# A change to a kernel

A Trainium2 kernel in raw Bass. Each change is traced through the code before it is run; then its result is given, and at the end why.

## The inputs

The reference program's inputs, by name, type and shape:

~~~text
x: float32 [128, 32, 512]
cond_128: float32 [128, 128]
fside_S_0: float32 [32]
L0_cond_weight: float32 [32, 8, 9]
L0_cond_c_weight: float32 [32, 128]
L0_ffn_base_W: float32 [512, 512]
L0_ffn_base_b: float32 [512]
L0_ffn_router_W: float32 [15, 512]
L0_ffn_router_b: float32 [15]
L0_ffn_A: float32 [8, 16, 512]
L0_ffn_B: float32 [8, 512, 16]
L0_ffn_expert_map: int32 [15]
~~~

## The kernel

This version passes the check below. Parts that the changes do not touch are left out, as marked.

~~~python
from contextlib import ExitStack
import concourse.bass as bass
from concourse import mybir
F32 = mybir.dt.float32
BF16 = mybir.dt.bfloat16
F32R = mybir.dt.float32r
I32 = mybir.dt.int32
ALU = mybir.AluOpType
ACT = mybir.ActivationFunctionType
AX_X = mybir.AxisListType.X
P = 128
N, C, L = 128, 32, 512
TAPS, GROUPS, PAD = 9, 4, 4
E, R = 8, 16
ROUTES = 2 * E - 1
TOP = E
LORA_SCALE = 32.0 / 16.0
LOWEST = -3.0e38
CG = C // GROUPS
BP = P // CG
Q = P // CG
TILES = N * C // P
BLK = L // BP
BLKI = BLK + 1
MK = BLK // 2
EDGE = P // 2
START = 4
RUNS = BP // 4
HR = E * R
FRONT = HR + ROUTES + 1
WIDE = FRONT + L
BANK = 512
HALF = L // 2
XRING = 4
URING = 4
UNROLL = 4
WARM_UP, WARM_BETWEEN = 9, 3
W_OWN, W_REACH = (0, 2, 4, 6), (1, 3, 5, 7)
W_SUM, W_QUARTERS = (8, 9, 11, 12), (10, 13)
W_ALL = 14
W_PIECES = (slice(0, 2), slice(2, 4), slice(4, 8), slice(8, 11), slice(11, 14))
def build(nc, x_first, x_units, x_edges, x_rows, conv_w, cond, wide_w, up_w, biases, expert_map, out):
    ctx = ExitStack()
    with ctx:
        def sb(name, shape, dt=F32):
            return ctx.enter_context(nc.sbuf_tensor(name, shape, dt))
        def pb(name, shape):
            return ctx.enter_context(nc.psum_tensor(name, shape, F32))
        def sem(name):
            return ctx.enter_context(nc.semaphore(name))
        conv_sb = sb("conv_sb", [P, W_ALL, P])
        conv_hi = sb("conv_hi", [P, W_ALL, P], F32R)
        conv_lo = sb("conv_lo", [P, W_ALL, P], F32R)
        cond_in_sb = sb("cond_in_sb", [P, N + C + GROUPS])
        cond_t_sb = cond_in_sb[:, 0:N]
        cond_w_in_sb = cond_in_sb[:, N:N + C].rearrange("p (g o) -> p g o", g=GROUPS)
        conv_b_sb = cond_in_sb[:, N + C:]
        cond_w_sb = sb("cond_w_sb", [P, GROUPS, BP, CG])
        cond_sb = sb("cond_sb", [P, GROUPS, N])
        wide_sb = sb("wide_sb", [P, RUNS, WIDE])
        wide_hi = sb("wide_hi", [P, RUNS, WIDE], F32R)
        wide_lo = sb("wide_lo", [P, RUNS, WIDE], F32R)
        biases_sb = sb("biases_sb", [P, L + ROUTES])
        base_b_sb = biases_sb[:, 0:L]
        router_b_sb = biases_sb[:, L:]
        up_sb = sb("up_sb", [P, L])
        up_hi = sb("up_hi", [P, L], F32R)
        up_lo = sb("up_lo", [P, L], F32R)
        map_i = sb("map_i", [P, ROUTES], I32)
        map_f = sb("map_f", [P, ROUTES])
# ... lines 71 to 86 left out
        y_hi = [sb(f"y_hi{i}", [P, RUNS, P], F32R) for i in range(2)]
        y_lo = [sb(f"y_lo{i}", [P, RUNS, P], F32R) for i in range(2)]
        logits = [sb(f"logits{i}", [P, ROUTES]) for i in range(2)]
        minus_best = [sb(f"minus_best{i}", [P, 1]) for i in range(2)]
        top = [sb(f"top{i}", [P, TOP]) for i in range(2)]
        exps = [sb(f"exps{i}", [P, ROUTES]) for i in range(2)]
        total = [sb(f"total{i}", [P, 1]) for i in range(2)]
        inv = [sb(f"inv{i}", [P, 1]) for i in range(2)]
# ... lines 95 to 108 left out
        cond_ps = hwt_bank[:, :].rearrange("p (g n) -> p g n", g=GROUPS)
        conv_w_in = [sem(f"conv_w_in{i}") for i in range(len(W_PIECES))]
        cond_in = sem("cond_in")
        cond_w_ready = sem("cond_w_ready")
        wide_in = [sem(f"wide_in{i}") for i in range(RUNS)]
        up_in = sem("up_in")
        biases_in = sem("biases_in")
        map_in = sem("map_in")
        zeros_ready = sem("zeros_ready")
        conv_hi_ready = sem("conv_hi_ready")
        conv_lo_first = sem("conv_lo_first")
        conv_lo_ready = sem("conv_lo_ready")
        x_loaded = [sem(f"x_loaded{i}") for i in range(START)]
        x_hi_ready = sem("x_hi_ready")
        x_lo_first = sem("x_lo_first")
        x_lo_ready = sem("x_lo_ready")
        cond_summed = sem("cond_summed")
        cond_biased = sem("cond_biased")
# ... lines 127 to 130 left out
        map_ready = sem("map_ready")
# ... lines 132 to 147 left out
        conv_done = sem("conv_done")
        y_rows_ready = sem("y_rows_ready")
        y_ready = sem("y_ready")
        y_hi_ready = sem("y_hi_ready")
        y_lo_first = sem("y_lo_first")
        y_lo_ready = sem("y_lo_ready")
        front_done = sem("front_done")
        linear_done = sem("linear_done")
        logits_ready = sem("logits_ready")
        top_ready = sem("top_ready")
        best_ready = sem("best_ready")
        exps_ready = sem("exps_ready")
        inv_ready = sem("inv_ready")
# ... lines 161 to 171 left out
        def steps_of(eng, step):
            for t in range(UNROLL):
                step(t, t, t // 2, t // 4)
            with eng.Fori(1, TILES // UNROLL - 2) as group:
                for k in range(UNROLL):
                    step(group * UNROLL + k, k, group * (UNROLL // 2) + k // 2, group)
            for t in range(TILES - 2 * UNROLL, TILES + 1):
                step(t, t % UNROLL, t // 2, t // 4)
        def from_tile(t, least):
            return not isinstance(t, int) or t >= least
        def up_to_tile(t, most):
            return not isinstance(t, int) or t <= most
        def x_low(ops, i, ready):
            ops.tensor_tensor(x_lo[i][:, :, :], x_in[i][:, :, :], x_hi[i][:, :, :].bitcast(F32),
                              ALU.subtract).then_inc(ready, 1)
# ... lines 187 to 190 left out
        def sums_of(t, k):
            if isinstance(t, int) and t >= TILES - 2:
                return conv_banks[:, :, :] if t == TILES - 2 else wide_ps[0][:, :, :]
            return wide_ps[k % 2][:, :, :]
# ... lines 195 to 200 left out
        def rest_of(t, k):
            return sums_of(t, k)[:, 0, FRONT + HALF:FRONT + HALF + ROUTES]
        def weight_of(t, k):
            return sums_of(t, k)[:, 0, FRONT + HALF + 2 * E:FRONT + HALF + 2 * E + ROUTES]
        block = ctx.enter_context(nc.Block())
        @block.sync
        def _(sync):
            def load_wide(r):
                sync.dma_start(wide_sb[:, r, :], wide_w[:, r, :]).then_inc(wide_in[r], 16)
            def load_x(i):
                sync.dma_start(x_in[i][:, :, :], x_first[i]).then_inc(x_loaded[i], 16)
            def load_conv(piece):
                own = W_PIECES[piece]
                sync.dma_start(conv_sb[:, own, :], conv_w[:, own, :])\
                    .then_inc(conv_w_in[piece], 16)
            def load_terms(t, i):
                sync.dma_start(terms[i][:, :, :, :], x_units[t - START])\
                    .then_inc(terms_loaded[i], 16)
            def load_edges(p, j):
                sync.dma_start(edges[j][:, :, :, :], x_edges[p - START // 2])\
                    .then_inc(edges_loaded[j], 16)
# ... lines 222 to 230 left out
            load_x(2)
            sync.wait_ge(wide_in[1], 16)
            load_x(3)
            load_terms(START, 0)
            sync.dma_start(biases_sb[:, :], biases.partition_broadcast(P)).then_inc(biases_in, 16)
            sync.wait_ge(wide_in[3], 16)
            load_conv(3)
            load_edges(START // 2, 0)
            load_terms(START + 1, 1)
            sync.dma_start(up_sb[:, :], up_w).then_inc(up_in, 16)
            sync.wait_ge(x_loaded[3], 16)
            sync.dma_start(xr[0][:, :], x_rows[0]).then_inc(xr_loaded[0], 16)
            load_terms(START + 2, 2)
            load_edges(START // 2 + 1, 1)
            sync.dma_start(xr[1][:, :], x_rows[1]).then_inc(xr_loaded[1], 16)
            load_conv(4)
            load_terms(START + 3, 3)
            def step(t, k, p, q):
                if from_tile(t, 2):
                    sync.wait_ge(out_added, t - 1)
                    sync.dma_start(out[t - 2], xr[(k - 2) % XRING][:, :])\
                        .then_inc(stored[(k - 2) % XRING], 16)
                if from_tile(t, 1) and up_to_tile(t, TILES - 2):
                    i = (k + 1) % XRING
                    if from_tile(t, 3):
                        sync.wait_ge(stored[i], (t - 3 - i) * 4 + 16)
                    sync.dma_start(xr[i][:, :], x_rows[t + 1]).then_inc(xr_loaded[i], 16)
                if up_to_tile(t, TILES - 9):
                    sync.wait_ge(terms_lo_ready, t + 1)
                    load_terms(t + 8, k % URING)
                    if k % 2 == 0:
                        sync.wait_ge(edge_lo_ready, p + 1)
                        load_edges(p + 4, k // 2)
# ... lines 264 to 268 left out
            for i in range(XRING):
                sync.wait_ge(stored[i], 16 * (TILES // XRING + (1 if i == last else 0)))
        @block.scalar
        def _(act):
            for piece in range(2):
                own = W_PIECES[piece]
                act.dma_start(conv_sb[:, own, :], conv_w[:, own, :]).then_inc(conv_w_in[piece], 16)
            act.wait_ge(zeros_ready, 1)
            nc.scalar.activation(zero_exp[:, :], zeros[:, 0:1], ACT.Exp)
            act.dma_start(cond_in_sb[:, :], cond).then_inc(cond_in, 16)
            act.dma_start(map_i[:, :], expert_map.partition_broadcast(P)).then_inc(map_in, 16)
            def conv_high(piece):
                own = W_PIECES[piece]
                act.wait_ge(conv_w_in[piece], 16)
                nc.scalar.activation(conv_hi[:, own, :], conv_sb[:, own, :], ACT.Copy)\
                    .then_inc(conv_hi_ready, 1)
            def x_high(i):
                act.wait_ge(x_loaded[i], 16)
                nc.scalar.activation(x_hi[i][:, :, :], x_in[i][:, :, :], ACT.Copy)\
                    .then_inc(x_hi_ready, 1)
            def wide_high(runs):
                for r in runs:
                    act.wait_ge(wide_in[r], 16)
                    nc.scalar.activation(wide_hi[:, r, :], wide_sb[:, r, :], ACT.Copy)\
                        .then_inc(wide_hi_ready, 1)
            def exponentials(t, k):
                act.wait_ge(best_ready, t + 1)
                nc.scalar.activation(exps[k % 2][:, :], logits[k % 2][:, :], ACT.Exp,
                                     bias=minus_best[k % 2][:, 0:1],
                                     accum_out=total[k % 2][:, :]).then_inc(exps_ready, 1)
            def odd_up(t, i):
                act.wait_ge(terms_loaded[i], (t - START - i) * (16 // URING) + 16)
                if from_tile(t, START + 1):
                    act.wait_ge(differences_ready, t - START)
                nc.scalar.copy(odd_ps, terms[i][:, 1, :, :]).then_inc(odd_ready, 1)
# ... lines 304 to 315 left out
            def y_high(t, k):
                act.wait_ge(y_ready, t + 1)
                if from_tile(t, 2):
                    act.wait_ge(linear_done, t - 1)
                nc.scalar.activation(y_hi[k % 2][:, :, :], y[k % 2][:, :, :], ACT.Copy)\
                    .then_inc(y_hi_ready, 1)
            def hw_high(t, k):
                if from_tile(t, 2):
                    act.wait_ge(out_done, t - 1)
                act.wait_ge(hwt_done, t + 1)
                nc.scalar.activation(hw_hi[k % 2][:, :], hwt_of(t), ACT.Copy)\
                    .then_inc(hw_hi_ready, 1)
            conv_high(0)
            x_high(0)
            wide_high(range(1))
            conv_high(1)
            x_high(1)
            wide_high(range(1, RUNS - 1))
            y_high(0, 0)
            wide_high(range(RUNS - 1, RUNS))
            conv_high(2)
            x_high(2)
            x_high(3)
            odd_up(START, 0)
            y_high(1, 1)
            exponentials(0, 0)
            terms_high(START, 0)
            conv_high(3)
            edge_high(START // 2, 0)
            act.wait_ge(up_in, 16)
            nc.scalar.activation(up_hi[:, :], up_sb[:, :], ACT.Copy, scale=LORA_SCALE)\
                .then_inc(up_hi_ready, 1)
            def step(t, k, p, q):
                if from_tile(t, 1) and up_to_tile(t, TILES - 2):
                    y_high(t + 1, k + 1)
                if isinstance(t, int) and t == TILES - 1:
                    exponentials(t, k)
                    hw_high(t - 1, k - 1)
                    return
                if from_tile(t, 1):
                    hw_high(t - 1, k - 1)
                if from_tile(t, 1) and up_to_tile(t, TILES - 1):
                    exponentials(t, k)
                if from_tile(t, 1) and up_to_tile(t, TILES - 5):
                    terms_high(t + 4, k)
                    if k % 2 == 0:
                        edge_high(p + 2, k // 2)
                if up_to_tile(t, TILES - 6):
                    odd_up(t + 5, (k + 1) % URING)
                if isinstance(t, int) and t == 1:
                    conv_high(4)
# ... lines 367 to 371 left out
        def _(pool):
# ... lines 373 to 382 left out
            def conv_low_later(piece):
                pool.wait_ge(conv_hi_ready, piece + 1)
                conv_low(nc.gpsimd, piece, conv_lo_ready)
            def x_low_later(i):
                pool.wait_ge(x_hi_ready, i + 1)
                x_low(nc.gpsimd, i, x_lo_ready)
            conv_low_later(1)
            x_low_later(1)
            pool.wait_ge(map_in, 16)
            nc.gpsimd.tensor_copy(map_f[:, :], map_i[:, :]).then_inc(map_ready, 1)
            conv_low_later(2)
            x_low_later(2)
            x_low_later(3)
            def bias_rows(t, k):
                pool.wait_ge(xr_loaded[k], (t - k) * 4 + 16)
                nc.gpsimd.tensor_tensor(xr[k][:, :], xr[k][:, :], base_b_sb[:, :], ALU.add)\
                    .then_inc(xr_biased, 1)
            def terms_low(t, i):
                pool.wait_ge(terms_hi_ready, t - START + 1)
                nc.gpsimd.tensor_tensor(terms_lo[i % 2][:, :, :, :], terms[i][:, :, :, :],
                                        terms_hi[i % 2][:, :, :, :].bitcast(F32), ALU.subtract)\
                    .then_inc(terms_lo_ready, 1)
            def edge(p, j):
                pool.wait_ge(edges_loaded[j], (p - START // 2 - j) * 8 + 16)
                nc.gpsimd.tensor_tensor(edges[j][:, 0, :, :], edges[j][:, 0, :, :],
                                        edges[j][:, 1, :, :], ALU.subtract).then_inc(edge_ready, 1)
            def edge_low(p, j):
                pool.wait_ge(edge_hi_ready, p - START // 2 + 1)
                nc.gpsimd.tensor_tensor(edge_lo[:, :, :], edges[j][:, 0, :, :],
                                        edge_hi[:, :, :].bitcast(F32), ALU.subtract)\
                    .then_inc(edge_lo_ready, 1)
            def y_low(t, k, tiles=1):
                pool.wait_ge(y_hi_ready, t + 1)
                nc.gpsimd.tensor_tensor(y_lo[k % 2][:, :, :], y[k % 2][:, :, :],
                                        y_hi[k % 2][:, :, :].bitcast(F32), ALU.subtract)\
                    .then_inc(y_lo_ready, tiles)
            y_low(1, 1, 2)
            edge(START // 2, 0)
            conv_low_later(3)
            def step(t, k, p, q):
                if isinstance(t, int) and t == 0:
                    terms_low(t + 4, k)
                    edge_low(p + 2, k // 2)
                    pool.wait_ge(biases_in, 16)
                    bias_rows(t, k)
                    return
                if isinstance(t, int) and t == 1:
                    y_low(t + 1, k + 1)
                    bias_rows(t, k)
                else:
                    if up_to_tile(t, TILES - 1):
                        bias_rows(t, k)
                    if up_to_tile(t, TILES - 2):
                        y_low(t + 1, k + 1)
                if up_to_tile(t, TILES - 5):
                    terms_low(t + 4, k)
                    if k % 2 == 0:
                        edge_low(p + 2, k // 2)
                    elif up_to_tile(t, TILES - 7):
                        edge(p + 3, 1 - k // 2)
                if isinstance(t, int) and t == 1:
                    conv_low_later(4)
            steps_of(pool, step)
        @block.tensor
        def _(pe):
            def keep_warm(bank, count):
                for n in range(count):
                    nc.tensor.matmul(bank, zeros[:, 0:P], zeros[:, :], start=True, stop=True)
            X_HIGH, X_W_REST, X_REST = (conv_hi, x_hi), (conv_lo, x_hi), (conv_hi, x_lo)
            def conv_first(t, products=(X_HIGH, X_W_REST, X_REST)):
                for w, a in products:
                    for j, blocks in ((W_OWN[t], t % 2), (W_REACH[t], 1 - t % 2)):
                        mm = nc.tensor.matmul(first_ps[:, t % 2, :, :], w[:, j, :],
                                              a[t][:, :, blocks:blocks + BLK],
                                              start=w is conv_hi and a is x_hi and j == W_OWN[t],
                                              stop=a is x_lo and j == W_REACH[t])
                return mm
            def conv_first_late(t):
                pe.wait_ge(x_lo_ready, t)
                pe.wait_ge(conv_lo_ready, 2)
                pe.wait_ge(y_rows_ready, t - 1)
                conv_first(t).then_inc(conv_done, 1)
            def conv(t, g, p):
                h = g % 2
                pe.wait_ge(terms_lo_ready, t - START + 1)
# ... lines 468 to 483 left out
            FRONT_BANK, NEXT_BANK = 0, 1
            HIGH, W_REST, Y_REST = (y_hi, wide_hi), (y_hi, wide_lo), (y_lo, wide_hi)
            def linear(t, k, runs, banks=(FRONT_BANK, NEXT_BANK),
                       products=(HIGH, W_REST, Y_REST), last=(RUNS - 1, Y_REST)):
                for r in runs:
                    for product in products:
                        a, w = product
                        for b in banks:
                            columns = (0, FRONT + HALF) if b == FRONT_BANK else (FRONT + HALF, WIDE)
                            mm = nc.tensor.matmul(
                                sums_of(t, k)[:, b, 0:columns[1] - columns[0]], a[k % 2][:, r, :],
                                w[:, r, columns[0]:columns[1]],
                                start=r == 0 and product is HIGH,
                                stop=r == last[0] and product is last[1])
                return mm
            def cond_sums(groups):
                for g in groups:
                    mm = nc.tensor.matmul(cond_ps[:, g, :],
                                          cond_w_sb[:, g, :, :].rearrange("p r o -> p (r o)"),
                                          cond_t_sb[:, :], start=True, stop=True)
                mm.then_inc(cond_summed, 1)
# ... lines 505 to 529 left out
            for t in range(2):
# ... lines 531 to 540 left out
                else:
                    pe.wait_ge(conv_lo_ready, 1)
                    conv_first(t, (X_W_REST,))
                    pe.wait_ge(x_lo_ready, 1)
                conv_first(t, (X_REST,)).then_inc(conv_done, 1)
            pe.wait_ge(cond_biased, 1)
            cond_sums(range(2, GROUPS))
            keep_warm(wide_ps[1][:, 1, :], WARM_BETWEEN)
            def first_step():
                runs = range(RUNS)
                pe.wait_ge(y_hi_ready, 1)
                for r in runs:
                    pe.wait_ge(wide_hi_ready, r + 1)
                    linear(0, 0, (r,), products=(HIGH,))
                for r in runs[:RUNS // 2]:
                    pe.wait_ge(wide_lo_ready, r + 1)
                    linear(0, 0, (r,), products=(W_REST,))
                pe.wait_ge(y_lo_first, 1)
                linear(0, 0, runs, products=(Y_REST,), last=(RUNS - 1, W_REST))
                pe.wait_ge(wide_lo_ready, RUNS)
                for bank, done in ((FRONT_BANK, front_done), (NEXT_BANK, linear_done)):
                    linear(0, 0, runs[RUNS // 2:], (bank,), (W_REST,), (RUNS - 1, W_REST))\
                        .then_inc(done, 1)
                conv_first_late(2)
                conv_first_late(3)
            def last_steps(t, k):
                if t == TILES - 2:
                    pe.wait_ge(y_lo_ready, t + 1)
                    pe.wait_ge(y_rows_ready, TILES)
                    linear(t, k, range(RUNS), (FRONT_BANK,)).then_inc(front_done, 1)
                    turn_hw(t - 1, k - 1)
                    linear(t, k, range(2), (NEXT_BANK,))
                    pe.wait_ge(y_lo_ready, t + 2)
                    pe.wait_ge(out_added, t - 1)
                    linear(t + 1, k + 1, range(RUNS), (FRONT_BANK,)).then_inc(front_done, 1)
                    up(t - 1, k - 1)
                    linear(t, k, range(2, RUNS), (NEXT_BANK,)).then_inc(linear_done, 1)
                elif t == TILES - 1:
                    turn_hw(t - 1, k - 1)
                    linear(t, k, range(RUNS), (NEXT_BANK,)).then_inc(linear_done, 1)
                    turn_hw(t, k)
                    up(t - 1, k - 1)
                else:
                    up(t - 1, k - 1, ((FRONT_BANK,), (NEXT_BANK,)))
            def step(t, k, p, q):
                runs = range(RUNS)
                if isinstance(t, int) and t >= TILES - 2:
                    return last_steps(t, k)
                if isinstance(t, int) and t == 0:
                    first_step()
                else:
                    pe.wait_ge(y_lo_ready, t + 1)
                    if from_tile(t, 2):
                        pe.wait_ge(out_added, t - 1)
                    linear(t, k, runs, (FRONT_BANK,)).then_inc(front_done, 1)
                    turn_hw(t - 1, k - 1)
                    linear(t, k, runs[:3], (NEXT_BANK,))
                    up(t - 1, k - 1)
                    linear(t, k, runs[3:], (NEXT_BANK,)).then_inc(linear_done, 1)
                if from_tile(t, 1) and up_to_tile(t, TILES - 4):
                    conv(t + 3, (k + 3) % GROUPS, p + 2)
            steps_of(pe, step)
        @block.vector
        def _(dve):
            def add_out(t, k):
                dve.wait_ge(xr_biased, t + 1)
                dve.wait_ge(out_done, t + 1)
                rows = xr[k][:, :].rearrange("p (b n) -> p b n", b=2)
                nc.vector.tensor_tensor(rows, linear_sums(t, k), rows, ALU.add)\
                    .then_inc(out_added, 1)
            def condition_first(t):
                dve.wait_ge(conv_done, t + 1)
                c = cond_sb[:, t, 0:Q]
                nc.vector.tensor_tensor(
                    y_rows[t % 2][:, :, :, :],
                    first_ps[:, t % 2, :, :].rearrange("p n (k a) -> p n a k", a=2),
                    c.unsqueeze(2).unsqueeze(3).to_broadcast([P, Q, 2, MK]), ALU.add)\
                    .then_inc(y_rows_ready, 1)
            def condition(t, g, q):
                h = g % 2
                shared, other = 1 - h, h
                rows = y_rows[h]
                reached = slice(EDGE, P) if h == 0 else slice(0, EDGE)
                dve.wait_ge(conv_done, t + 1)
                c = cond_sb[:, g, bass.ds(q * Q, Q)]
                nc.vector.tensor_tensor(rows[:, :, shared, :], conv_ps[:, h, 0, :, :],
                                        c.unsqueeze(2).to_broadcast([P, Q, MK]), ALU.add)\
                    .then_inc(common_ready, 1)
                dve.wait_ge(common_ready, t - START + 1)
                nc.vector.tensor_tensor(rows[:, :, other, :], conv_ps[:, h, 1, :, :],
                                        rows[:, :, shared, :], ALU.add).then_inc(own_ready, 1)
                dve.wait_ge(own_ready, t - START + 1)
                nc.vector.tensor_tensor(rows[reached, :, shared, :], edge_ps[reached],
                                        rows[reached, :, shared, :], ALU.add)\
                    .then_inc(y_rows_ready, 1)
            def difference(t, i):
                dve.wait_ge(odd_ready, t - START + 1)
                nc.vector.tensor_tensor(terms[i][:, 0, :, :], terms[i][:, 0, :, :], odd_ps,
                                        ALU.subtract).then_inc(differences_ready, 1)
            def choose(t, k):
                i = k % 2
                dve.wait_ge(front_done, t + 1)
                nc.vector.tensor_tensor(logits[i][:, :], sums_of(t, k)[:, 0, HR:HR + ROUTES],
                                        router_b_sb[:, :], ALU.add).then_inc(logits_ready, 1)
                dve.wait_ge(logits_ready, t + 1)
                nc.vector.tensor_reduce(minus_best[i][:, :], logits[i][:, :], AX_X, ALU.max,
                                        negate=True).then_inc(best_ready, 1)
                nc.vector.max(top[i][:, :], logits[i][:, :]).then_inc(top_ready, 1)
            def mark(t, k):
                i = k % 2
                if not from_tile(t, 1):
                    dve.wait_ge(top_ready, 1)
                nc.vector.match_replace(rest_of(t, k), top[i][:, :], logits[i][:, :], LOWEST)\
                    .then_inc(rest_ready, 1)
            def weigh(t, k):
                i = k % 2
                dve.wait_ge(exps_ready, t + 1)
                nc.vector.reciprocal(inv[i][:, :], total[i][:, :]).then_inc(inv_ready, 1)
                dve.wait_ge(rest_ready, t + 1)
                nc.vector.scalar_tensor_tensor(out=weight_of(t, k), in0=rest_of(t, k),
                                               scalar=LOWEST, in1=exps[i][:, :],
                                               op0=ALU.is_equal, op1=ALU.mult)\
                    .then_inc(weight_ready, 1)
                dve.wait_ge(weight_ready, t + 1)
                nc.vector.tensor_tensor(spread[i][:, :, :], is_expert[:, :, :],
                                        weight_of(t, k).unsqueeze(1).to_broadcast([P, E, ROUTES]),
                                        ALU.mult).then_inc(spread_ready, 1)
                dve.wait_ge(spread_ready, t + 1)
                nc.vector.tensor_reduce(expert_w[i][:, :], spread[i][:, :, :], AX_X, ALU.add)\
                    .then_inc(expert_w_ready, 1)
                if from_tile(t, 2):
                    dve.wait_ge(hwt_done, t - 1)
                dve.wait_ge(inv_ready, t + 1)
                dve.wait_ge(expert_w_ready, t + 1)
                nc.vector.scalar_tensor_tensor(
                    out=hw[i][:, :].rearrange("p (e r) -> p e r", e=E),
                    in0=sums_of(t, k)[:, 0, 0:HR].rearrange("p (e r) -> p e r", e=E),
                    scalar=inv[i][:, 0:1],
                    in1=expert_w[i][:, :].unsqueeze(2).to_broadcast([P, E, R]),
                    op0=ALU.mult, op1=ALU.mult).then_inc(hw_ready, 1)
            def turn(t, k):
                dve.wait_ge(y_rows_ready, t + 1)
                if from_tile(t, 2):
                    dve.wait_ge(y_lo_ready, t - 1)
                nc.vector.transpose(
                    y[k % 2][:, :, :].rearrange("p r (n o) -> p n r o", n=Q),
                    y_rows[k % 2][:, :, :, :].rearrange("p n a k -> p n (a k)"))\
                    .then_inc(y_ready, 1)
            def hw_low(t, k):
                if from_tile(t, 1) and up_to_tile(t, TILES - 2):
                    dve.wait_ge(top_ready, t + 2)
                dve.wait_ge(hw_hi_ready, t + 1)
                if from_tile(t, 2):
                    dve.wait_ge(out_done, t - 1)
                nc.vector.tensor_tensor(hw_lo[k % 2][:, :], hwt_of(t),
                                        hw_hi[k % 2][:, :].bitcast(F32), ALU.subtract)\
                    .then_inc(hw_lo_ready, 1)
# ... lines 698 to 701 left out
            def wide_low(r):
                dve.wait_ge(wide_hi_ready, r + 1)
                nc.vector.tensor_tensor(wide_lo[:, r, :], wide_sb[:, r, :],
                                        wide_hi[:, r, :].bitcast(F32), ALU.subtract)\
                    .then_inc(wide_lo_ready, 1)
            def bias_condition(n):
                groups = slice(2 * n, 2 * n + 2)
                dve.wait_ge(cond_summed, n + 1)
                nc.vector.tensor_tensor(
                    cond_sb[:, groups, :], cond_ps[:, groups, :],
                    conv_b_sb[:, groups].unsqueeze(2).to_broadcast([P, 2, N]), ALU.add)\
                    .then_inc(cond_biased, 1)
                dve.wait_ge(cond_biased, n + 1)
            wide_low(0)
            dve.wait_ge(map_ready, 1)
            for e in range(E):
                nc.vector.tensor_scalar(is_expert[:, e, :], map_f[:, :], float(e), None,
                                        ALU.is_equal).then_inc(is_expert_ready, 1)
            bias_condition(0)
            condition_first(0)
            turn(0, 0)
            wide_low(1)
            dve.wait_ge(y_hi_ready, 1)
            nc.vector.tensor_tensor(y_lo[0][:, :, :], y[0][:, :, :],
                                    y_hi[0][:, :, :].bitcast(F32), ALU.subtract)\
                .then_inc(y_lo_first, 1)
            wide_low(2)
            wide_low(3)
            condition_first(1)
            turn(1, 1)
            bias_condition(1)
            difference(START, 0)
            dve.wait_ge(biases_in, 16)
            choose(0, 0)
            mark(0, 0)
            dve.wait_ge(is_expert_ready, E)
            weigh(0, 0)
            def step(t, k, p, q):
                if isinstance(t, int) and t < START - 2:
                    condition_first(t + 2)
                elif up_to_tile(t, TILES - 3):
                    condition(t + 2, (k + 2) % GROUPS, q + (k + 2) // GROUPS)
                if up_to_tile(t, TILES - 3):
                    turn(t + 2, k + 2)
                if isinstance(t, int) and t == 0:
                    dve.wait_ge(up_hi_ready, 1)
                    nc.vector.scalar_tensor_tensor(out=up_lo[:, :], in0=up_sb[:, :],
                                                   scalar=LORA_SCALE,
                                                   in1=up_hi[:, :].bitcast(F32), op0=ALU.mult,
                                                   op1=ALU.subtract).then_inc(up_lo_ready, 1)
                    return hw_low(0, 0)
                if isinstance(t, int) and t == 1:
                    add_out(0, 0)
                if up_to_tile(t, TILES - 5):
                    difference(t + 4, k)
                if up_to_tile(t, TILES - 1):
                    choose(t, k)
                if isinstance(t, int) and t == TILES - 1:
                    add_out(t - 2, (k - 2) % UNROLL)
                    dve.wait_ge(top_ready, t + 1)
                    mark(t, k)
                    weigh(t, k)
                    hw_low(t - 1, k - 1)
                    return
                if from_tile(t, 2):
                    hw_low(t - 1, k - 1)
                if isinstance(t, int) and t == 1:
                    dve.wait_ge(top_ready, t + 1)
                if up_to_tile(t, TILES - 1):
                    mark(t, k)
                    weigh(t, k)
                if from_tile(t, 2) and up_to_tile(t, TILES - 3):
                    add_out(t - 1, (k - 1) % UNROLL)
            steps_of(dve, step)
            add_out(TILES - 2, (TILES - 2) % UNROLL)
            dve.wait_ge(xr_biased, TILES)
# ... lines 778 to 782 left out
def kernel(x, cond_128, fside_S_0, L0_cond_weight, L0_cond_c_weight, L0_ffn_base_W, L0_ffn_base_b,
# ... lines 784 to 826 left out
    given = {
# ... lines 828 to 830 left out
        "x_rows": x.reshape(N // Q, Q, GROUPS, CG, L).transpose(0, 2, 1, 3, 4).reshape(TILES, P, L),
        "conv_w": conv.reshape(W_ALL, P, P).transpose(1, 0, 2),
        "cond": np.concatenate([np.asarray(cond_128).T, np.asarray(L0_cond_c_weight).T,
                                np.tile(np.asarray(fside_S_0).reshape(GROUPS, CG).T, (BP, 1))],
                               axis=1),
        "wide_w": np.concatenate(columns, axis=2),
        "up_w": np.asarray(L0_ffn_B).transpose(0, 2, 1).reshape(E * R, L),
        "biases": np.concatenate([L0_ffn_base_b, L0_ffn_router_b]),
        "expert_map": L0_ffn_expert_map,
    }
    nc = bacc.Bacc("TRN2", target_bir_lowering=False, num_devices=1)
    arrays, args = {}, []
    for name, a in given.items():
        a = np.ascontiguousarray(a)
        arrays[name] = a
        args.append(nc.dram_tensor(name, a.shape, mybir.dt.from_np(a.dtype),
                                   kind="ExternalInput").ap())
    out = nc.dram_tensor("out", (TILES, P, L), F32, kind="ExternalOutput").ap()
# ... lines 849 to 853 left out
~~~

## The check

Each version is built for the chip and then run in the instruction-level simulator with its race detector on. The run must end, and the outputs must be finite and agree with the reference within bounds. A version can fail by a data race, a semaphore race, a deadlock, NaN or inf, wrong values, a read of memory that it has not written, or a refusal by the build. The simulator fills memory that was never written with NaN and refuses most reads of bytes that still belong to an earlier tile.

## Change 1, to the kernel above

~~~diff
--- before.py
+++ after.py
@@ -34,12 +34,12 @@
 XRING = 4
 URING = 4
 UNROLL = 4
-WARM_UP, WARM_BETWEEN = 9, 3
+WARM_UP, WARM_BETWEEN = 9, 2
 W_OWN, W_REACH = (0, 2, 4, 6), (1, 3, 5, 7)
 W_SUM, W_QUARTERS = (8, 9, 11, 12), (10, 13)
 W_ALL = 14
 W_PIECES = (slice(0, 2), slice(2, 4), slice(4, 8), slice(8, 11), slice(11, 14))
-def build(nc, x_first, x_units, x_edges, x_rows, conv_w, cond, wide_w, up_w, biases, expert_map, out):
+def build(nc, x_first, x_units, x_edges, x_rows, conv_w, cond, wide_w, up_w, base_b, expert_map, out):
     ctx = ExitStack()
     with ctx:
         def sb(name, shape, dt=F32):
@@ -51,18 +51,17 @@
         conv_sb = sb("conv_sb", [P, W_ALL, P])
         conv_hi = sb("conv_hi", [P, W_ALL, P], F32R)
         conv_lo = sb("conv_lo", [P, W_ALL, P], F32R)
-        cond_in_sb = sb("cond_in_sb", [P, N + C + GROUPS])
+        cond_in_sb = sb("cond_in_sb", [P, N + C + GROUPS + ROUTES])
         cond_t_sb = cond_in_sb[:, 0:N]
         cond_w_in_sb = cond_in_sb[:, N:N + C].rearrange("p (g o) -> p g o", g=GROUPS)
-        conv_b_sb = cond_in_sb[:, N + C:]
+        conv_b_sb = cond_in_sb[:, N + C:N + C + GROUPS]
+        router_b_sb = cond_in_sb[:, N + C + GROUPS:]
         cond_w_sb = sb("cond_w_sb", [P, GROUPS, BP, CG])
         cond_sb = sb("cond_sb", [P, GROUPS, N])
         wide_sb = sb("wide_sb", [P, RUNS, WIDE])
         wide_hi = sb("wide_hi", [P, RUNS, WIDE], F32R)
         wide_lo = sb("wide_lo", [P, RUNS, WIDE], F32R)
-        biases_sb = sb("biases_sb", [P, L + ROUTES])
-        base_b_sb = biases_sb[:, 0:L]
-        router_b_sb = biases_sb[:, L:]
+        base_b_sb = sb("base_b_sb", [P, L])
         up_sb = sb("up_sb", [P, L])
         up_hi = sb("up_hi", [P, L], F32R)
         up_lo = sb("up_lo", [P, L], F32R)
@@ -112,7 +111,7 @@
         cond_w_ready = sem("cond_w_ready")
         wide_in = [sem(f"wide_in{i}") for i in range(RUNS)]
         up_in = sem("up_in")
-        biases_in = sem("biases_in")
+        base_b_in = sem("base_b_in")
         map_in = sem("map_in")
         zeros_ready = sem("zeros_ready")
         conv_hi_ready = sem("conv_hi_ready")
@@ -232,12 +231,12 @@
             sync.wait_ge(wide_in[1], 16)
             load_x(3)
             load_terms(START, 0)
-            sync.dma_start(biases_sb[:, :], biases.partition_broadcast(P)).then_inc(biases_in, 16)
             sync.wait_ge(wide_in[3], 16)
             load_conv(3)
             load_edges(START // 2, 0)
             load_terms(START + 1, 1)
             sync.dma_start(up_sb[:, :], up_w).then_inc(up_in, 16)
+            sync.dma_start(base_b_sb[:, :], base_b.partition_broadcast(P)).then_inc(base_b_in, 16)
             sync.wait_ge(x_loaded[3], 16)
             sync.dma_start(xr[0][:, :], x_rows[0]).then_inc(xr_loaded[0], 16)
             load_terms(START + 2, 2)
@@ -270,12 +269,14 @@
                 sync.wait_ge(stored[i], 16 * (TILES // XRING + (1 if i == last else 0)))
         @block.scalar
         def _(act):
-            for piece in range(2):
+            def load_conv(piece):
                 own = W_PIECES[piece]
                 act.dma_start(conv_sb[:, own, :], conv_w[:, own, :]).then_inc(conv_w_in[piece], 16)
+            load_conv(0)
+            act.dma_start(cond_in_sb[:, :], cond).then_inc(cond_in, 16)
+            load_conv(1)
             act.wait_ge(zeros_ready, 1)
             nc.scalar.activation(zero_exp[:, :], zeros[:, 0:1], ACT.Exp)
-            act.dma_start(cond_in_sb[:, :], cond).then_inc(cond_in, 16)
             act.dma_start(map_i[:, :], expert_map.partition_broadcast(P)).then_inc(map_in, 16)
             def conv_high(piece):
                 own = W_PIECES[piece]
@@ -291,7 +292,15 @@
                     act.wait_ge(wide_in[r], 16)
                     nc.scalar.activation(wide_hi[:, r, :], wide_sb[:, r, :], ACT.Copy)\
                         .then_inc(wide_hi_ready, 1)
+            def bias_condition(n):
+                act.wait_ge(cond_summed, n + 1)
+                for g in range(2 * n, 2 * n + 2):
+                    nc.scalar.activation(cond_sb[:, g, :], cond_ps[:, g, :], ACT.Identity,
+                                         bias=conv_b_sb[:, g:g + 1]).then_inc(cond_biased, 1)
             def exponentials(t, k):
+                act.wait_ge(top_ready, t + 1)
+                nc.scalar.activation(minus_best[k % 2][:, :], top[k % 2][:, 0:1], ACT.Copy,
+                                     scale=-1.0).then_inc(best_ready, 1)
                 act.wait_ge(best_ready, t + 1)
                 nc.scalar.activation(exps[k % 2][:, :], logits[k % 2][:, :], ACT.Exp,
                                      bias=minus_best[k % 2][:, 0:1],
@@ -330,12 +339,14 @@
             wide_high(range(1))
             conv_high(1)
             x_high(1)
-            wide_high(range(1, RUNS - 1))
+            bias_condition(0)
+            wide_high(range(1, 2))
             y_high(0, 0)
-            wide_high(range(RUNS - 1, RUNS))
+            wide_high(range(2, RUNS))
             conv_high(2)
             x_high(2)
             x_high(3)
+            bias_condition(1)
             odd_up(START, 0)
             y_high(1, 1)
             exponentials(0, 0)
@@ -346,13 +357,15 @@
             nc.scalar.activation(up_hi[:, :], up_sb[:, :], ACT.Copy, scale=LORA_SCALE)\
                 .then_inc(up_hi_ready, 1)
             def step(t, k, p, q):
+                if isinstance(t, int) and t == 1:
+                    hw_high(0, 0)
                 if from_tile(t, 1) and up_to_tile(t, TILES - 2):
                     y_high(t + 1, k + 1)
                 if isinstance(t, int) and t == TILES - 1:
                     exponentials(t, k)
                     hw_high(t - 1, k - 1)
                     return
-                if from_tile(t, 1):
+                if from_tile(t, 2):
                     hw_high(t - 1, k - 1)
                 if from_tile(t, 1) and up_to_tile(t, TILES - 1):
                     exponentials(t, k)
@@ -388,8 +401,6 @@
                 x_low(nc.gpsimd, i, x_lo_ready)
             conv_low_later(1)
             x_low_later(1)
-            pool.wait_ge(map_in, 16)
-            nc.gpsimd.tensor_copy(map_f[:, :], map_i[:, :]).then_inc(map_ready, 1)
             conv_low_later(2)
             x_low_later(2)
             x_low_later(3)
@@ -416,32 +427,33 @@
                 nc.gpsimd.tensor_tensor(y_lo[k % 2][:, :, :], y[k % 2][:, :, :],
                                         y_hi[k % 2][:, :, :].bitcast(F32), ALU.subtract)\
                     .then_inc(y_lo_ready, tiles)
-            y_low(1, 1, 2)
             edge(START // 2, 0)
             conv_low_later(3)
             def step(t, k, p, q):
                 if isinstance(t, int) and t == 0:
                     terms_low(t + 4, k)
                     edge_low(p + 2, k // 2)
-                    pool.wait_ge(biases_in, 16)
+                    y_low(t + 2, k + 2, 3)
+                    pool.wait_ge(base_b_in, 16)
                     bias_rows(t, k)
                     return
                 if isinstance(t, int) and t == 1:
+                    bias_rows(t, k)
+                    edge(p + 3, 1 - k // 2)
+                    terms_low(t + 4, k)
+                    y_low(t + 2, k + 2)
+                    conv_low_later(4)
+                    return
+                if up_to_tile(t, TILES - 1):
+                    bias_rows(t, k)
+                if from_tile(t, 3) and up_to_tile(t, TILES - 2):
                     y_low(t + 1, k + 1)
-                    bias_rows(t, k)
-                else:
-                    if up_to_tile(t, TILES - 1):
-                        bias_rows(t, k)
-                    if up_to_tile(t, TILES - 2):
-                        y_low(t + 1, k + 1)
                 if up_to_tile(t, TILES - 5):
                     terms_low(t + 4, k)
                     if k % 2 == 0:
                         edge_low(p + 2, k // 2)
                     elif up_to_tile(t, TILES - 7):
                         edge(p + 3, 1 - k // 2)
-                if isinstance(t, int) and t == 1:
-                    conv_low_later(4)
             steps_of(pool, step)
         @block.tensor
         def _(pe):
@@ -458,10 +470,14 @@
                                               stop=a is x_lo and j == W_REACH[t])
                 return mm
             def conv_first_late(t):
+                pe.wait_ge(y_rows_ready, t - 1)
+                pe.wait_ge(conv_hi_ready, 3)
+                pe.wait_ge(x_hi_ready, t + 1)
+                conv_first(t, (X_HIGH,))
+                pe.wait_ge(conv_lo_ready, 2)
+                conv_first(t, (X_W_REST,))
                 pe.wait_ge(x_lo_ready, t)
-                pe.wait_ge(conv_lo_ready, 2)
-                pe.wait_ge(y_rows_ready, t - 1)
-                conv_first(t).then_inc(conv_done, 1)
+                conv_first(t, (X_REST,)).then_inc(conv_done, 1)
             def conv(t, g, p):
                 h = g % 2
                 pe.wait_ge(terms_lo_ready, t - START + 1)
@@ -543,7 +559,7 @@
                     conv_first(t, (X_W_REST,))
                     pe.wait_ge(x_lo_ready, 1)
                 conv_first(t, (X_REST,)).then_inc(conv_done, 1)
-            pe.wait_ge(cond_biased, 1)
+            pe.wait_ge(cond_biased, 2)
             cond_sums(range(2, GROUPS))
             keep_warm(wide_ps[1][:, 1, :], WARM_BETWEEN)
             def first_step():
@@ -562,7 +578,18 @@
                     linear(0, 0, runs[RUNS // 2:], (bank,), (W_REST,), (RUNS - 1, W_REST))\
                         .then_inc(done, 1)
                 conv_first_late(2)
+            def second_step():
+                runs = range(RUNS)
+                pe.wait_ge(y_hi_ready, 2)
+                linear(1, 1, runs, (FRONT_BANK,), (HIGH,))
+                linear(1, 1, runs, (FRONT_BANK,), (W_REST,))
+                pe.wait_ge(y_lo_first, 2)
+                linear(1, 1, runs, (FRONT_BANK,), (Y_REST,)).then_inc(front_done, 1)
                 conv_first_late(3)
+                turn_hw(0, 0)
+                linear(1, 1, runs[:3], (NEXT_BANK,))
+                up(0, 0)
+                linear(1, 1, runs[3:], (NEXT_BANK,)).then_inc(linear_done, 1)
             def last_steps(t, k):
                 if t == TILES - 2:
                     pe.wait_ge(y_lo_ready, t + 1)
@@ -588,6 +615,8 @@
                     return last_steps(t, k)
                 if isinstance(t, int) and t == 0:
                     first_step()
+                elif isinstance(t, int) and t == 1:
+                    second_step()
                 else:
                     pe.wait_ge(y_lo_ready, t + 1)
                     if from_tile(t, 2):
@@ -642,25 +671,22 @@
                 dve.wait_ge(front_done, t + 1)
                 nc.vector.tensor_tensor(logits[i][:, :], sums_of(t, k)[:, 0, HR:HR + ROUTES],
                                         router_b_sb[:, :], ALU.add).then_inc(logits_ready, 1)
-                dve.wait_ge(logits_ready, t + 1)
-                nc.vector.tensor_reduce(minus_best[i][:, :], logits[i][:, :], AX_X, ALU.max,
-                                        negate=True).then_inc(best_ready, 1)
+            def best(t, k):
+                i = k % 2
                 nc.vector.max(top[i][:, :], logits[i][:, :]).then_inc(top_ready, 1)
             def mark(t, k):
                 i = k % 2
-                if not from_tile(t, 1):
-                    dve.wait_ge(top_ready, 1)
                 nc.vector.match_replace(rest_of(t, k), top[i][:, :], logits[i][:, :], LOWEST)\
                     .then_inc(rest_ready, 1)
             def weigh(t, k):
                 i = k % 2
                 dve.wait_ge(exps_ready, t + 1)
-                nc.vector.reciprocal(inv[i][:, :], total[i][:, :]).then_inc(inv_ready, 1)
                 dve.wait_ge(rest_ready, t + 1)
                 nc.vector.scalar_tensor_tensor(out=weight_of(t, k), in0=rest_of(t, k),
                                                scalar=LOWEST, in1=exps[i][:, :],
                                                op0=ALU.is_equal, op1=ALU.mult)\
                     .then_inc(weight_ready, 1)
+                nc.vector.reciprocal(inv[i][:, :], total[i][:, :]).then_inc(inv_ready, 1)
                 dve.wait_ge(weight_ready, t + 1)
                 nc.vector.tensor_tensor(spread[i][:, :, :], is_expert[:, :, :],
                                         weight_of(t, k).unsqueeze(1).to_broadcast([P, E, ROUTES]),
@@ -680,15 +706,16 @@
                     op0=ALU.mult, op1=ALU.mult).then_inc(hw_ready, 1)
             def turn(t, k):
                 dve.wait_ge(y_rows_ready, t + 1)
-                if from_tile(t, 2):
+                if isinstance(t, int) and t < 4:
+                    if t >= 2:
+                        dve.wait_ge(y_hi_ready, t - 1)
+                else:
                     dve.wait_ge(y_lo_ready, t - 1)
                 nc.vector.transpose(
                     y[k % 2][:, :, :].rearrange("p r (n o) -> p n r o", n=Q),
                     y_rows[k % 2][:, :, :, :].rearrange("p n a k -> p n (a k)"))\
                     .then_inc(y_ready, 1)
             def hw_low(t, k):
-                if from_tile(t, 1) and up_to_tile(t, TILES - 2):
-                    dve.wait_ge(top_ready, t + 2)
                 dve.wait_ge(hw_hi_ready, t + 1)
                 if from_tile(t, 2):
                     dve.wait_ge(out_done, t - 1)
@@ -704,74 +731,88 @@
                 nc.vector.tensor_tensor(wide_lo[:, r, :], wide_sb[:, r, :],
                                         wide_hi[:, r, :].bitcast(F32), ALU.subtract)\
                     .then_inc(wide_lo_ready, 1)
-            def bias_condition(n):
-                groups = slice(2 * n, 2 * n + 2)
-                dve.wait_ge(cond_summed, n + 1)
-                nc.vector.tensor_tensor(
-                    cond_sb[:, groups, :], cond_ps[:, groups, :],
-                    conv_b_sb[:, groups].unsqueeze(2).to_broadcast([P, 2, N]), ALU.add)\
-                    .then_inc(cond_biased, 1)
-                dve.wait_ge(cond_biased, n + 1)
+            def y_low(t, k):
+                dve.wait_ge(y_hi_ready, t + 1)
+                nc.vector.tensor_tensor(y_lo[k][:, :, :], y[k][:, :, :],
+                                        y_hi[k][:, :, :].bitcast(F32), ALU.subtract)\
+                    .then_inc(y_lo_first, 1)
             wide_low(0)
+            dve.wait_ge(cond_biased, 2)
+            condition_first(0)
+            turn(0, 0)
+            wide_low(1)
+            y_low(0, 0)
+            wide_low(2)
+            wide_low(3)
+            condition_first(1)
+            turn(1, 1)
+            dve.wait_ge(map_in, 16)
+            nc.vector.tensor_copy(map_f[:, :], map_i[:, :]).then_inc(map_ready, 1)
             dve.wait_ge(map_ready, 1)
             for e in range(E):
                 nc.vector.tensor_scalar(is_expert[:, e, :], map_f[:, :], float(e), None,
                                         ALU.is_equal).then_inc(is_expert_ready, 1)
-            bias_condition(0)
-            condition_first(0)
-            turn(0, 0)
-            wide_low(1)
-            dve.wait_ge(y_hi_ready, 1)
-            nc.vector.tensor_tensor(y_lo[0][:, :, :], y[0][:, :, :],
-                                    y_hi[0][:, :, :].bitcast(F32), ALU.subtract)\
-                .then_inc(y_lo_first, 1)
-            wide_low(2)
-            wide_low(3)
-            condition_first(1)
-            turn(1, 1)
-            bias_condition(1)
+            choose(0, 0)
+            dve.wait_ge(logits_ready, 1)
+            best(0, 0)
             difference(START, 0)
-            dve.wait_ge(biases_in, 16)
-            choose(0, 0)
+            dve.wait_ge(top_ready, 1)
             mark(0, 0)
+            y_low(1, 1)
             dve.wait_ge(is_expert_ready, E)
             weigh(0, 0)
+            dve.wait_ge(cond_biased, GROUPS)
             def step(t, k, p, q):
-                if isinstance(t, int) and t < START - 2:
-                    condition_first(t + 2)
-                elif up_to_tile(t, TILES - 3):
-                    condition(t + 2, (k + 2) % GROUPS, q + (k + 2) // GROUPS)
-                if up_to_tile(t, TILES - 3):
-                    turn(t + 2, k + 2)
                 if isinstance(t, int) and t == 0:
+                    condition_first(2)
+                    turn(2, 2)
+                    choose(1, 1)
+                    dve.wait_ge(logits_ready, 2)
+                    best(1, 1)
                     dve.wait_ge(up_hi_ready, 1)
                     nc.vector.scalar_tensor_tensor(out=up_lo[:, :], in0=up_sb[:, :],
                                                    scalar=LORA_SCALE,
                                                    in1=up_hi[:, :].bitcast(F32), op0=ALU.mult,
                                                    op1=ALU.subtract).then_inc(up_lo_ready, 1)
-                    return hw_low(0, 0)
+                    dve.wait_ge(top_ready, 2)
+                    mark(1, 1)
+                    hw_low(0, 0)
+                    weigh(1, 1)
+                    return
                 if isinstance(t, int) and t == 1:
                     add_out(0, 0)
-                if up_to_tile(t, TILES - 5):
-                    difference(t + 4, k)
-                if up_to_tile(t, TILES - 1):
+                    condition_first(3)
+                    turn(3, 3)
+                    difference(START + 1, 1)
+                    return
+                if up_to_tile(t, TILES - 3):
+                    condition(t + 2, (k + 2) % GROUPS, q + (k + 2) // GROUPS)
+                    turn(t + 2, k + 2)
+                if isinstance(t, int) and t == TILES - 1:
                     choose(t, k)
-                if isinstance(t, int) and t == TILES - 1:
+                    dve.wait_ge(logits_ready, t + 1)
+                    best(t, k)
                     add_out(t - 2, (k - 2) % UNROLL)
                     dve.wait_ge(top_ready, t + 1)
                     mark(t, k)
                     weigh(t, k)
                     hw_low(t - 1, k - 1)
                     return
-                if from_tile(t, 2):
+                if isinstance(t, int) and t == TILES:
                     hw_low(t - 1, k - 1)
-                if isinstance(t, int) and t == 1:
+                    return
+                if up_to_tile(t, TILES - 2):
+                    choose(t, k)
+                    dve.wait_ge(logits_ready, t + 1)
+                    hw_low(t - 1, k - 1)
+                    best(t, k)
+                    if up_to_tile(t, TILES - 5):
+                        difference(t + 4, k)
                     dve.wait_ge(top_ready, t + 1)
-                if up_to_tile(t, TILES - 1):
+                    if up_to_tile(t, TILES - 3):
+                        add_out(t - 1, (k - 1) % UNROLL)
                     mark(t, k)
                     weigh(t, k)
-                if from_tile(t, 2) and up_to_tile(t, TILES - 3):
-                    add_out(t - 1, (k - 1) % UNROLL)
             steps_of(dve, step)
             add_out(TILES - 2, (TILES - 2) % UNROLL)
             dve.wait_ge(xr_biased, TILES)
@@ -831,11 +872,12 @@
         "x_rows": x.reshape(N // Q, Q, GROUPS, CG, L).transpose(0, 2, 1, 3, 4).reshape(TILES, P, L),
         "conv_w": conv.reshape(W_ALL, P, P).transpose(1, 0, 2),
         "cond": np.concatenate([np.asarray(cond_128).T, np.asarray(L0_cond_c_weight).T,
-                                np.tile(np.asarray(fside_S_0).reshape(GROUPS, CG).T, (BP, 1))],
+                                np.tile(np.asarray(fside_S_0).reshape(GROUPS, CG).T, (BP, 1)),
+                                np.tile(np.asarray(L0_ffn_router_b), (P, 1))],
                                axis=1),
         "wide_w": np.concatenate(columns, axis=2),
         "up_w": np.asarray(L0_ffn_B).transpose(0, 2, 1).reshape(E * R, L),
-        "biases": np.concatenate([L0_ffn_base_b, L0_ffn_router_b]),
+        "base_b": np.asarray(L0_ffn_base_b),
         "expert_map": L0_ffn_expert_map,
     }
     nc = bacc.Bacc("TRN2", target_bir_lowering=False, num_devices=1)
~~~

### Trace

1. Hunks in order.
- `WARM_BETWEEN` 3 to 2; `biases` renamed `base_b`.
- `cond_in_sb` becomes 128+32+4+15 = 179 columns. `conv_b_sb` is bounded to 4 columns, `router_b_sb` moves there, `base_b_sb` is [P, L], and `biases_in` becomes `base_b_in`.
- sync: the base bias load comes later.
- scalar: `cond` loads between conv pieces 0 and 1. `bias_condition` moves here (four increments of `cond_biased`), `minus_best` is made here, and `hw_high(0, 0)` leads step 1.
- pool: the map copy and `y_low(1, 1, 2)` go. Tile 2 is lowered in step 0 (+3), tile 3 in step 1.
- tensor: `conv_first_late` is split; `second_step` is new.
- vector: `choose` is split with `best`; `turn`, `hw_low`, the prologue and `step` are reordered.
- host: `cond` gains the router bias; `base_b` replaces `biases`.

2. Shapes and names. `np.tile(router_b, (P, 1))` gives [128, 15], because the old 1-D concatenate shows a 1-D bias. The host array is 128+32+4+15 = 179 wide, equal to the tile. SBUF loses 15 columns in one tensor and gains 15 in another. The dict order ends `up_w, base_b, expert_map`, as in the new signature.

3. Is `router_b_sb` landed before `choose(0, 0)`? DVE waits `cond_biased` 2 first. That comes from ACT after `cond_summed` 1, a matmul over `cond_t_sb` of the same DMA. The PE or weight-side wait on `cond_in` is in left-out lines, but one DMA semaphore covers the whole tile. The same chain covers `conv_b_sb` as the ACT bias, a [P,1] operand, which the engine takes. Only pool reads `base_b_sb`, after `base_b_in` 16.

4. `cond_biased` counts. `bias_condition(0)` gives 2 and `bias_condition(1)` gives 4. PE waits 2 before `cond_sums(range(2, GROUPS))`, so both ACT reads of that bank are over. DVE waits 2 before `condition_first(0)` and `(1)`, which read groups 0 and 1. It waits `GROUPS` = 4 before tiles 2 and 3.
Can `turn_hw(0, 0)` overwrite `cond_ps` too early? `hw_ready` 1 comes from `weigh(0, 0)`, which waits `exps_ready` 1. That exponential is behind `bias_condition(1)` on ACT, a strict FIFO by the Trainium skill's TensorE page, and behind ACT's own `best_ready` wait. The body of `turn_hw` is partly left out, but `hw[0]` must be its operand.

5. Prologue deadlock? ACT runs conv_high 0 and 1, x_high 0 and 1, then waits `cond_summed` 1. Pool's low parts for piece 1 and tile 1 need only what ACT has already issued, so PE can get through both first convolutions. ACT then does wide run 1, and `y_high(0, 0)` waits `y_ready` 1, which DVE gives after `condition_first(0)`. DVE's `wide_low(1)` has `wide_hi_ready` 2. `wide_low(2)` and `(3)` follow ACT's `wide_high(range(2, RUNS))`. `choose(0, 0)` needs `front_done` 1, whose inputs (`y_lo_first` 1, `wide_lo_ready` 4) DVE issued earlier. `best` gives `top_ready` 1 and ACT makes the exponential. `difference(START, 0)` has `odd_up` ahead of it on ACT. `y_low(1, 1)` needs `y_hi_ready` 2, which precedes `exponentials(0, 0)` on ACT. No cycle.

6. `minus_best`. `top[:, 0:1]` is the largest logit, so Copy with scale -1 gives -max. The exponential waits for its own producer through `best_ready` t+1. Could `best(t)` overwrite `top` while ACT still reads tile t-2? DVE passed `exps_ready` t-1 in `weigh(t-2)`, after that read. The same wait protects `logits`, `exps`, `total` and `minus_best`.

7. DVE step 0. `condition_first(2)` needs `conv_done` 3 from `first_step`. `turn(2, 2)` overwrites `y[0]`: ACT's read is covered by `y_hi_ready` 1, and the low-part read is earlier on DVE itself than `condition_first(2)`, whose `y_rows_ready` 3 `turn(2, 2)` waits for. `choose(1, 1)` needs `front_done` 2, given before `conv_first_late(3)`. `mark(1, 1)` follows `top_ready` 2. `hw_low(0, 0)` needs `hw_hi_ready` 1. ACT now does `hw_high(0, 0)` before `y_high(2, 2)`, waiting on PE's `turn_hw(0, 0)`. `weigh(1, 1)` needs `exps_ready` 2. ACT first passes `y_high(2, 2)`, with `y_ready` 3 and `linear_done` 1 both given.

8. `second_step`. The front bank starts at run 0 of HIGH and stops at run 3 of `Y_REST`; the next bank starts in `runs[:3]` and ends in `runs[3:]`. `y_lo_first` 2 guards `y_lo[1]`. DVE marks bank 0 of `wide_ps[1]` only after `front_done` 2, while PE then writes bank 1 of it. So the PSUM page's bank-by-quadrant collision rule is respected. `conv_first_late(3)` waits `y_rows_ready` 2, so `first_ps[:, 1]` has been read. Piece 2 needs `conv_hi_ready` 3 and `conv_lo_ready` 2; x tile 3 needs `x_hi_ready` 4 and `x_lo_ready` 3. All match.

9. `y_lo_ready`. Pool step 0 gives 3 after tile 2, step 1 gives 4 after tile 3, step 2 gives none, and step 3 gives 5 after tile 4. PE at t=2 waits 3, at t=3 waits 4. `turn(4)` waits 3, `turn(5)` waits 4. Does pool overwrite `y_lo[0]` too early? `y_hi_ready` 3 implies `linear_done` 1. For `y_lo[1]`, `y_hi_ready` 4 implies `linear_done` 2. Closed.

10. Does the delayed `conv_low_later(4)` lock? It follows `y_low(3)`, which needs ACT's `y_high(3)` in step 2, hence `linear_done` 2 and `y_ready` 4. Those need `up(0, 0)`, `condition_first(3)` and the end of ACT step 1, where `terms_high(5, 1)` needs `differences_ready` 2 from DVE step 1. None needs tile 4's convolution. The bodies of `conv` and `terms_high` are partly left out, but tile 5 is the first user of its slot of two.

11. Middle trip t=6. DVE: condition and turn of 8, choose 6, hw_low 5, best 6, difference 10, add_out 5, mark and weigh 6. ACT: y_high 7, hw_high 5, exponentials 6, terms_high 10, edge_high 5, odd_up 11. ACT gives `hw_hi_ready` 6 before it needs `top_ready` 7. `add_out(5)` needs `up(5)`, which needs `hw_low(5)` just issued, and `xr_biased` 6 from pool step 5. PE finishes front 6 first and next waits `out_added` 6 at t=7. Every wait has an earlier producer.

12. Tail. At 126 no `add_out` runs; at 127 DVE does choose, best, add_out 125, mark, weigh, hw_low 126. ACT does the exponential before `hw_high(126)`, the same order. Step 128 lowers 127. PE's `out_added` 125 at step 126 is met by `add_out(124)` in step 125. The removed `top_ready` wait in `hw_low` is replaced by the explicit one before each `mark`.

13. The map copy on DVE waits `map_in` 16, then `map_ready` 1; `is_expert_ready` reaches 8 before `weigh`. The reciprocal moved behind the mask product, and `inv_ready` is still waited on.

14. Weighing: nothing found fails. The riskiest new access is `turn(2, 2)` and `turn(3, 3)` overwriting `y` without `y_lo_ready`; `dve.wait_ge(y_hi_ready, t - 1)` closes it against ACT's read, and `dve.wait_ge(y_rows_ready, t + 1)`, for an increment that DVE makes after its own earlier `y_low`, closes it against that read. What remains is bank placement and waits in left-out lines. The forecast is a pass.

Verdict before the run: it passes the check (chance of passing: 86 in 100).

### Result

The version passed the check. It also gave the right result on a Trainium2 chip.

## Why change 1 passed

A near version deadlocked:

~~~text
DeadlockException: Deadlock detected!
simulate(): machine quiescent with 15 timeline(s) still parked — deadlock:
  The program has branches, so an instruction said to be still to come may never run.
  Core 0: PE is stuck at I-1569 (Matmult, kernel.py:539): hw_lo_ready (Sem178) is 31 and must be >= 32. Everything found on this core that adds to it has run; DVE I-2180 (TensorTensor, kernel.py:721) is the last in program order.
[cut]
~~~

From that version to this one:

~~~diff
--- before.py
+++ after.py
@@ -672,5 +672,6 @@
                 nc.vector.tensor_tensor(logits[i][:, :], sums_of(t, k)[:, 0, HR:HR + ROUTES],
                                         router_b_sb[:, :], ALU.add).then_inc(logits_ready, 1)
-                dve.wait_ge(logits_ready, t + 1)
+            def best(t, k):
+                i = k % 2
                 nc.vector.max(top[i][:, :], logits[i][:, :]).then_inc(top_ready, 1)
             def mark(t, k):
@@ -753,4 +754,6 @@
                                         ALU.is_equal).then_inc(is_expert_ready, 1)
             choose(0, 0)
+            dve.wait_ge(logits_ready, 1)
+            best(0, 0)
             difference(START, 0)
             dve.wait_ge(top_ready, 1)
@@ -765,4 +768,6 @@
                     turn(2, 2)
                     choose(1, 1)
+                    dve.wait_ge(logits_ready, 2)
+                    best(1, 1)
                     dve.wait_ge(up_hi_ready, 1)
                     nc.vector.scalar_tensor_tensor(out=up_lo[:, :], in0=up_sb[:, :],
@@ -786,4 +791,6 @@
                 if isinstance(t, int) and t == TILES - 1:
                     choose(t, k)
+                    dve.wait_ge(logits_ready, t + 1)
+                    best(t, k)
                     add_out(t - 2, (k - 2) % UNROLL)
                     dve.wait_ge(top_ready, t + 1)
@@ -792,7 +799,12 @@
                     hw_low(t - 1, k - 1)
                     return
+                if isinstance(t, int) and t == TILES:
+                    hw_low(t - 1, k - 1)
+                    return
                 if up_to_tile(t, TILES - 2):
+                    choose(t, k)
+                    dve.wait_ge(logits_ready, t + 1)
                     hw_low(t - 1, k - 1)
-                    choose(t, k)
+                    best(t, k)
                     if up_to_tile(t, TILES - 5):
                         difference(t + 4, k)
~~~

`TILES` is 128 * 32 / 128 = 32, and `steps_of` runs `step` through t = `TILES`. The vector step lowers the tile before it, so tile 31 is lowered only at t = 32. Before the change `if from_tile(t, 2): hw_low(t - 1, k - 1)`, which has no upper bound on t, did this. The change moves `hw_low` under `if up_to_tile(t, TILES - 2)`, which is false at 32. The new branch `if isinstance(t, int) and t == TILES: hw_low(t - 1, k - 1)` restores it.

The near version lacks that branch. It increments `hw_lo_ready` once at t = 0, 29 times at t = 2 to 30 and once at t = 31, which makes 31. The message says the same: `hw_lo_ready (Sem178) is 31 and must be >= 32`, with everything that adds to it run. The stuck PE matmul is likely the first of `up(31)` that reads `hw_lo`, which waits for the last low part. The rule comes from the code and the message: each tile needs its own increment. The other edits, `best` split off and `choose` put ahead of `hw_low`, change no count of `hw_lo_ready`.

The new overwrite of `y` is ordered by `dve.wait_ge(y_hi_ready, t - 1)` against ACT's read, and the low part of that slot stands earlier on the vector queue than the increment of `y_rows_ready` that `turn` waits for. The added waits of steps 0 and 1 all have earlier producers.

The trace in hindsight. The forecast was right. Step 12 decided it, by finding the final lowering, though with wrong tile numbers. "Step 128 lowers 127" is false: step 32 lowers 31. Likewise "At 126", "at 127" are 30 and 31, and "`out_added` 125 at step 126" is 29 at step 30, met by `add_out(28)` in step 29. Step 6's "The same wait protects `logits`, `exps`, `total` and `minus_best`" is false for `exps` and `total`: ACT writes them and the vector engine reads them, so `act.wait_ge(top_ready, t + 1)`, behind the earlier `weigh`, guards them. It guards `minus_best` only by way of ACT's wait: ACT alone now writes and reads that tensor, and `act.wait_ge(top_ready, t + 1)`, behind the vector engine's wait for `exps_ready` t-1, keeps the overwrite behind the earlier read. Steps 3, 4, 8 and 10 leaned on left-out lines (`cond_in` waits, `turn_hw`, bank placement, `conv`, `terms_high`). The pass in the simulator and the right result on a chip show no fault there.

To carry over. When a pipelined step that serves tile t-1 is moved under a guard on t, compute the tile count and total the semaphore increments through the extra trip at t = `TILES`, against the last wait.
